# A change to a kernel

A Trainium2 kernel in raw Bass. Each change is traced through the code before it is run; then its result is given, and at the end why.

## The inputs

The reference program's inputs, by name, type and shape:

~~~text
L0_attn_x: float32 [2, 1024, 256]
L0_attn_slope_rate: float32 [16, 1, 1]
L0_attn_W_qkvu: float32 [1024, 256]
L0_attn_W_out: float32 [256, 256]
L0_ffn_wg: float32 [8, 256]
L0_ffn_sh_gate: float32 [512, 256]
L0_ffn_sh_up: float32 [512, 256]
L0_ffn_sh_down: float32 [256, 512]
L0_ffn_ex_gate: float32 [8, 512, 256]
L0_ffn_ex_up: float32 [8, 512, 256]
L0_ffn_ex_down: float32 [8, 256, 512]
L0_c: float32 [2, 256]
L0_wmod: float32 [256, 1536]
~~~

## The kernel

This version passes the check below. Parts that the changes do not touch are left out, as marked.

~~~python
import numpy as np
from contextlib import ExitStack
import concourse.bass as bass
from concourse import mybir
P = 128
B, S, D = 2, 1024, 256
KD = D // P
NH, DH = 16, 16
HP = P // DH
NT = B * S // P
NC = S // P
NE, FF, NSH = 8, 512, 8
KF = FF // P
TOP = 2
PIECE = KD * FF
NPIECE = 3
SLOT = 2 * NPIECE * PIECE
SHARED_AT = NE * SLOT + 4 * NH * P
NG = TOP * NT + NE - 1
ROW = 2 * D + 4
ACC = B * S + P
LN_EPS, RMS_EPS = 1e-5, 1e-6
QSTRIDE = 4
XPOOL = 3
RT_PICKED, RT_DONE = 17, 35
def build(nc, t):
    f32, bf16, i32, u32 = mybir.dt.float32, mybir.dt.bfloat16, mybir.dt.int32, mybir.dt.uint32
    ALU, ACT, AX = mybir.AluOpType, mybir.ActivationFunctionType, mybir.AxisListType
    ctx = ExitStack()
    with ctx:
        def sb(name, shape, dt=f32):
            return ctx.enter_context(nc.sbuf_tensor(name, shape, dt))
        def sem(name):
            return ctx.enter_context(nc.semaphore(name))
# ... lines 35 to 37 left out
        def in_att(n):
            at[0] += n
            return att[:, at[0] - n:at[0]]
        qT = in_att(KD * B * S).rearrange("p (k n) -> p k n", k=KD)
        uT = in_att(KD * B * S).rearrange("p (k n) -> p k n", k=KD)
# ... lines 43 to 76 left out
        tmp = sb("tmp", [P, 11 * 2 * D + D + ROW - 2 * D])
        used = [0]
        def carve(n, dt=f32):
            words = n if dt == f32 else n // 2
            used[0] += words
            return tmp[:, used[0] - words:used[0]] if dt == f32 else tmp[:, used[0] - words:used[0]].bitcast(dt)
        def two(n=D):
            return carve(2 * n).rearrange("p (a n) -> p a n", a=2)
        def two_t():
            return carve(2 * D).rearrange("p (a k n) -> p a k n", a=2, k=KD)
        xn = two()
        carve(ROW - 2 * D)
# ... lines 89 to 102 left out
        def stage(x, q):
            if isinstance(x, int):
                at_ = (x + 1) * SLOT + 2 * q * PIECE
                return wx[:, at_:at_ + 2 * PIECE].bitcast(f32)
            return wx[:].bitcast(f32)[:, bass.ds((x + 1) * (SLOT // 2) + q * PIECE, PIECE)]
        early_stage = qT.rearrange("p k n -> p (k n)")
        rt = wqkvu[:].rearrange("p k n -> p (k n)")
        rused = [0]
        def route(n, dt=f32):
            rused[0] += n
            a = rt[:, rused[0] - n:rused[0]]
            return a if dt == f32 else a.bitcast(dt)
        def route3(dt=f32):
            return route(NT * NE, dt).rearrange("p (t e) -> p t e", t=NT)
        lm, ex, pr, eq, pick, m1, m2, pr2, pos = (route3() for _ in range(9))
        gbw = [rt[:, i * D:(i + 1) * D] for i in range(2)]
# ... lines 119 to 125 left out
        slot_f = route(NG)
        slot_of = sb("slot_of", [1, NG], i32)
        wrow = sb("wrow", [P, B, NG])
        zer = sb("zer", [P, 2])
        dst_i = sb("dst_i", [P, NG], u32)
        ustrict = sb("ustrict", [P, P], bf16)
        onesb = sb("onesb", [P, P], bf16)
        rev = sb("rev", [P, NE])
        tok1 = sb("tok1", [P, NT])
        dummy = sb("spare", [P, 1])
        jt = sb("jt", [1, NG])
        cbc = h2s[:].rearrange("p t d -> p (t d)").bitcast(f32)[:, KD * 6 * D:KD * (6 * D + B * P)].rearrange(
            "p (k b n) -> p k b n", k=KD, b=B)
        wout = h2s[:].rearrange("p t d -> p (t d)").bitcast(f32)[:, KD * (6 * D + B * P):KD * (7 * D + B * P)].rearrange(
            "p (k n) -> p k n", k=KD)
        def diag_ap(t_, k):
            flat = t_.rearrange("p h n -> p (h n)")
            n0 = k * HP * P
            part = flat[:, n0:n0 + HP * P]
            return bass.AP(part.tensor, part.offset, [part.ap[0], [P + DH, HP], [1, DH]])
        ps = ctx.enter_context(nc.psum_tensor("ps", [P, 8, 512], f32))
        tabs = h2T.rearrange("p a k n -> p (a k n)")
        lag, causal, posn = tabs[:, 0:P], tabs[:, P:2 * P], tabs[:, 2 * P:3 * P + 1]
        early = sd.rearrange("p j h n -> p (j h n)").rearrange("p (a b c n) -> p a b c n", a=2, b=B, c=2)
        sgn, mag = early[:, 0], early[:, 1]
        def half(bank, at, n=P):
            return ps[:, bank, at:at + n]
        names = ("x w c mod z0 z1 lz v0 a0 v1 a1 v2 p2 v3 mc mr vm va st mv sdv rs nm xn tp he "
                 "qkp kh qkr qe ue "
                 "vp vr vb kp kd qd s sdm sg oe u umm kvv in_ sq y a r0 r x1 bs mv2 sd2 rc2 nm2 xn2 ha h h2 hi lo "
                 "tb hte lg le out cc ccb ge "
                 "cva cvd cvp fill ws wh wl rt rex rp sc1 sc2 mt2 "
                 "xt xe g u2 sl hh hi2 lo2 ht he2 yd ye acc gw gy meta0").split()
        s = {n: sem("s_" + n) for n in names}
        s_xg = [sem(f"s_xg{i}") for i in range(2)]
        s_st = [sem(f"s_st{i}") for i in range(2)]
        s_ld = [sem(f"s_ld{q}") for q in range(NPIECE)]
        s_qb = [sem(f"s_qb{i}") for i in range(2)]
        block = ctx.enter_context(nc.Block())
        def late(c, b, k):
            if k == 1:
                c, b = (c - 1, 1) if b == 0 else (c, 0)
            elif k == 2:
                c = c - 1
            if isinstance(c, int) and not (0 <= c < NC):
                return None
            return 2 * c + b, c + NC * b, b
        def steps(eng, step, ahead=None):
            for c in range(2):
                for b in range(2):
                    step(c, b)
            with eng.Fori(2, NC) as c:
                for b in range(2):
                    step(c, b)
            step(NC, 0)
            if ahead:
                ahead()
            step(NC, 1)
        def wait(eng, name, value):
            if not isinstance(value, int) or value > 0:
                eng.wait_ge(s[name] if isinstance(name, str) else name, value)
        def loop(eng, count, body):
            body(0)
            with eng.Fori(1, count) as i:
                body(i)
        def cols(tile):
            return bass.ts(tile, P)
        NF = NT + NG
        LO, MID, HI = 6, NT - 2, NT + 4
        LAST = HI + (NF - HI - 2) // 2 * 2
        def attention_over(e):
            e.wait_ge(s["le"], NT)
            e.wait_ge(s["lo"], NT)
            e.wait_ge(s["kvv"], KD * NT)
        def pipeline(eng, step, between=None, begin=-1):
            for f in range(-1, LO):
                if f >= begin:
                    step(f, f % 2)
                if between:
                    between(f)
            with eng.Fori(LO, MID, 2) as f:
                for j in range(2):
                    step(f + j, j, False)
            for f in range(MID, HI):
                step(f, f % 2)
            with eng.Fori(HI, LAST, 2) as f:
                for j in range(2):
                    step(f + j, j, True)
            for f in range(LAST, NF + 3):
                step(f, f % 2)
        def tile_at(f, k, p, routed):
            if isinstance(f, int):
                g = f - k
                return (g, g % 2, g >= NT) if 0 <= g < NF else None
            return f - k, (p - k) % 2, routed
        def inner_free(e, g, routed):
            if routed and not (isinstance(g, int) and g < NT + 2):
                wait(e, "ht", g - NT - 1)
            else:
                wait(e, "yd", g - 1)
        def place(g, p):
            c = (g - p) // 2
            return c + NC * p
        def weights(part, low):
            return low * NPIECE * PIECE + part * PIECE
        @block.sync
        def _(e):
            xin = t["x"].rearrange("(t p) d -> p t d", p=P)
            for g in range(4):
                e.dma_start(xres[:, 4 * g:4 * g + 4, :], xin[:, 4 * g:4 * g + 4, :]).then_inc(s["x"], 16)
            for q in range(NPIECE):
                e.dma_start(early_stage[:, q * PIECE:(q + 1) * PIECE], t["wexp"][NSH, :, q, :]).then_inc(s["ws"], 16)
            e.wait_ge(s["z0"], 2)
            zeros = qbd[0].rearrange("p k h n -> p (k h n)").bitcast(u32)
            rows = t["xg"].rearrange("(j p) d -> p j d", p=P)
            per = KD * HP * P * 2 // ROW
            nfill = 0
            for j in range(0, NG, per):
                m = min(per, NG - j)
                e.dma_start(rows[:, j:j + m, :], zeros[:, 0:m * ROW // 2].rearrange("p (j d) -> p j d", j=m)).then_inc(s["fill"], 16)
                nfill += 16
            e.dma_start(t["acc"][B * S:ACC, :], zeros[:, 0:D].bitcast(f32)).then_inc(s["fill"], 16)
            e.wait_ge(s["fill"], nfill + 16)
            def step(c, b):
                me = late(c, b, 0)
                if me is None:
                    return
                n, tile, _ = me
                if isinstance(c, int) and n == 0:
                    e.wait_ge(s["qe"], 2 * KD * NT // QSTRIDE)
                    e.wait_ge(s["z0"], 2)
                wait(e, "sg", 4 * n - 4)
                for h in range(HP):
                    rows = slice(h * DH, (h + 1) * DH)
                    e.dma_start(qbd[b][rows, :, h, :], qT[rows, :, cols(tile)]).then_inc(s_qb[b], 16)
            steps(e, step)
            def load_expert(x):
                for q in range(NPIECE):
                    if x:
                        e.wait_ge(s_ld[q], 16 * x)
                    e.dma_start(stage(x, q), t["wexp"][x, :, q, :]).then_inc(s_ld[q], 16)
            def load_rows(g, p, routed):
                if routed:
                    row = g - NT if isinstance(g, int) else e.snap(g - NT)
                    if isinstance(g, int) and g < NT + 2:
                        e.wait_ge(s["xe"], g - 1)
                    else:
                        wait(e, "meta0", g - 2 - NT + 1)
                    e.dma_start(xg[p].bitcast(u32).unsqueeze(1),
                                t["xg"].rearrange("(j p) d -> p j d", p=P)[:, bass.ds(row, 1), :]).then_inc(s_xg[p], 16)
                else:
                    if isinstance(g, int) and g < 2:
                        e.wait_ge(s["lo"], g + 1)
                        e.wait_ge(s["tp"], NT)
                    wait(e, "xe", g - 1)
                    e.dma_start(xg[p][:, 0:2 * D].unsqueeze(1), h2s[:, bass.ds(place(g, p), 1), 0:2 * D]).then_inc(s_xg[p], 16)
            def store_shared(g, p):
                wait(e, "ye", g + 1)
                e.dma_start(t["acc"][0:B * S, :].rearrange("(t p) d -> p t d", p=P)[:, bass.ds(place(g, p), 1), :],
                            yb[p].unsqueeze(1)).then_inc(s_st[p], 16)
            load_rows(0, 0, False)
            load_rows(1, 1, False)
            e.wait_ge(s["kh"], NT)
            e.wait_ge(s["qd"], NT)
            e.wait_ge(s["y"], NT)
            e.wait_ge(s["sg"], 4 * NT)
            load_expert(0)
            load_expert(1)
            e.wait_ge(s["lo"], NT)
            for x in range(NE):
                for g in range(2 * x + 2, 2 * x + 4):
                    if g < NT:
                        load_rows(g, g % 2, False)
                for g in range(2 * x - 4, 2 * x - 2):
                    if g >= 0:
                        store_shared(g, g % 2)
                if x + 2 < NE:
                    load_expert(x + 2)
            e.wait_ge(s["sc1"], 16 * NT)
            e.wait_ge(s["sc2"], 16 * NT)
            for g, done in ((0, 4), (1, 3), (2, None), (3, 2), (4, 1), (5, None)):
                load_rows(NT + g, g % 2, True)
                if done:
                    store_shared(NT - done, done % 2)
            end = NF - (NF - NT) % 2
            with e.Fori(NT + 6, end, 2) as g:
                for j in range(2):
                    load_rows(g + j, j, True)
            for g in range(end, NF):
                load_rows(g, g % 2, True)
            e.wait_ge(s["acc"], 16 * NG)
            for i in range(2):
                half_rows = slice(i * S, (i + 1) * S)
                e.dma_start(t["out"][half_rows, :], t["acc"][half_rows, :]).then_inc(s["out"], 16)
            e.wait_ge(s["out"], 32)
        @block.gpsimd
        def _(e):
            for b in range(2):
                e.memset(qbd[b], 0.0).then_inc(s["z0"], 1)
            for b in range(2):
                e.memset(vbd[b], 0.0).then_inc(s["z1"], 1)
            e.memset(kv, 0.0).then_inc(s["z1"], 1)
            for q in range(NPIECE):
                e.wait_ge(s["wh"], q + 1)
                at_ = SHARED_AT
                e.tensor_tensor(wx[:, at_ + weights(q, 1):at_ + weights(q, 1) + PIECE],
                                early_stage[:, q * PIECE:(q + 1) * PIECE],
                                wx[:, at_ + weights(q, 0):at_ + weights(q, 0) + PIECE], ALU.subtract).then_inc(s["wl"], 1)
            def step(c, b):
                if (me := late(c, b, 0)) is not None:
                    n, tile, _ = me
                    if isinstance(c, int) and n == 0:
                        e.wait_ge(s["qe"], 2 * KD * NT // QSTRIDE)
                        e.wait_ge(s["ue"], KD * NT // QSTRIDE)
                        e.wait_ge(s["p2"], 1)
                    wait(e, "sg", 4 * n - 4)
                    e.tensor_copy(kh[b], khT[:, :, cols(tile)]).then_inc(s["kh"], 1)
                    e.tensor_tensor(qdec[:, b], qT[:, :, cols(tile)], dq[:, :, :], ALU.mult).then_inc(s["qd"], 1)
                if (me := late(c, b, 1)) is not None:
                    n, tile, p = me
                    wait(e, "oe", n + 1)
                    if isinstance(c, int) and n == 0:
                        e.wait_ge(s["ue"], KD * NT // QSTRIDE)
                    wait(e, "a", n - 1)
                    e.tensor_tensor(yT[:, p], oT[:, p], uT[:, :, cols(tile)], ALU.mult).then_inc(s["y"], 1)
                if (me := late(c, b, 2)) is not None:
                    n, tile, p = me
                    wait(e, "xn2", n + 1)
                    e.tensor_tensor(xn2[:, p], xn2[:, p], modr[:, p, 2], ALU.mult).then_inc(s["ha"], 1)
                    wait(e, "ha", n + 1)
                    wait(e, "tb", n - 1)
                    wait(e, "hi", n - 1)
                    e.tensor_tensor(h2[:, p], xn2[:, p], modr[:, p, 1], ALU.add).then_inc(s["h2"], 1)
                    wait(e, "hi", n + 1)
                    wait(e, "h2", n + 1)
                    e.tensor_tensor(h2s[:, bass.ds(tile, 1), D:2 * D], h2[:, p:p + 1, :],
                                    h2s[:, bass.ds(tile, 1), 0:D], ALU.subtract).then_inc(s["lo"], 1)
            steps(e, step)
            attention_over(e)
            e.memset(dst_i[:], 0)
            def split_low(x):
                q = NPIECE - 1
                e.wait_ge(s["cva"], NPIECE * (x + 1))
                wait(e, "cvp", x)
                at_ = x * SLOT
                e.tensor_tensor(wx[:, at_ + weights(q, 1):at_ + weights(q, 1) + PIECE], stage(x, q),
                                wx[:, at_ + weights(q, 0):at_ + weights(q, 0) + PIECE], ALU.subtract).then_inc(s["cvp"], 1)
            def dispatch(which, tiles):
                for n in tiles:
                    e.indirect_dma_start(t["xg"], bass.IndirectOffsetOnAxis(ap=(idx1, idx2)[which][:, n:n + 1], axis=0),
                                         h2s[:, n, :].bitcast(u32), None).then_inc(s[("sc1", "sc2")[which]], 16)
# ... lines 377 to 394 left out
        def _(e):
# ... lines 396 to 399 left out
            NCONST = 144
# ... lines 401 to 481 left out
            def split_high(x, q):
                wait(e, "cvd", NPIECE * x)
                e.wait_ge(s_ld[q], 16 * x + 16)
                e.activation(wx[:, bass.ds(x * SLOT + weights(q, 0), PIECE)], stage(x, q), ACT.Copy).then_inc(s["cva"], 1)
            def step(f, p, routed=None):
                if (y := tile_at(f, 2, p, routed)) and y[2]:
                    g, q, _ = y
                    wait(e, "ht", g - NT + 1)
                    if not isinstance(g, int) or g >= NT + 2:
                        wait(e, "yd", g - 1)
                    e.activation(hsT[q], ps[:, 5, :].bitcast(bf16), ACT.Copy).then_inc(s["he2"], 1)
                if (y := tile_at(f, 2, p, routed)) and y[2]:
                    g, q, _ = y
                    wait(e, "meta0", g - NT + 1)
                    if not isinstance(g, int) or g >= NT + 2:
                        wait(e, "ye", g - 1)
                    e.activation(gbw[q].unsqueeze(1), modr[:, 0, 3:4, :], ACT.Copy,
                                 scale=wrow[:, 0, bass.ds(g - NT, 1)]).then_inc(s["gw"], 1)
                if (y := tile_at(f, 0, p, routed)):
                    g, q, _ = y
                    shared = not y[2]
                    wait(e, "g", g + 1)
                    wait(e, "hh", g - 1)
                    e.activation(sg[q], ps[:, 1 + 2 * q, :], ACT.Silu).then_inc(s["sl"], 1)
                    if shared and q == 1:
                        split_high((g - 1) // 2, 2)
                    elif shared and not (isinstance(g, int) and g == 0):
                        split_high(g // 2, 0)
                    wait(e, "hh", g + 1)
                    inner_free(e, g, y[2])
                    if isinstance(g, int) and g == 0:
                        e.wait_ge(s["a"], NT)
                    e.activation(hs[q][:, 0:FF], hf[q], ACT.Copy).then_inc(s["hi2"], 1)
                    if shared and q == 0 and not (isinstance(g, int) and g == 0):
                        split_high(g // 2, 1)
            def ahead():
                e.wait_ge(s["u"], NT)
                e.wait_ge(s["in_"], NT)
                step(-1, 1)
                step(0, 0)
            def extra(f):
                if f == -1:
                    e.wait_ge(s["rt"], 2)
                    e.activation(ex, lm, ACT.Exp).then_inc(s["rex"], 1)
                if f == 0:
                    split_high(0, 0)
                    split_high(0, 1)
            steps(e, step_attention, ahead)
            pipeline(e, step, extra, begin=1)
        @block.vector
        def _(e):
# ... lines 533 to 559 left out
            def normalise(i):
                for j in range(2):
                    n = 2 * i + j
                    wait(e, "tp", n - 1)
                    e.tensor_scalar(xn[:, j:j + 1, :], xres[:, bass.ds(n, 1), :], rs1[:, 1, bass.ds(n, 1)],
                                    rs1[:, 2, bass.ds(n, 1)], ALU.mult, ALU.add).then_inc(s["xn"], 1)
# ... lines 566 to 596 left out
            def scores(n, j):
                wait(e, "s", 4 * n + j + 1)
                wait(e, "sg", 4 * n + j - 3)
                e.tensor_tensor(sd[:, j], ps[:, 2 + j % 2, :].rearrange("p (h n) -> p h n", h=4),
                                decay[:, 4 * j:4 * j + 4, :], ALU.mult).then_inc(s["sdm"], 1)
# ... lines 602 to 642 left out
                        e.scalar_tensor_tensor(out=kv[:, p, k, :], in0=kv[:, p, k, :], scalar=bdec[:, k:k + 1],
                                               in1=um[:, k, :], op0=ALU.mult, op1=ALU.add).then_inc(s["kvv"], 1)
                if pr is not None:
                    wait(e, "nm2", m + 1)
                    wait(e, "h2", m - 1)
                    e.tensor_scalar(xn2[:, q:q + 1, :], xres[:, bass.ds(mt, 1), :], rs2[:, q, 3:4], rs2[:, q, 4:5],
                                    ALU.mult, ALU.add).then_inc(s["xn2"], 1)
            count = [0]
            def link(ins):
                ins.then_inc(s["rt"], 1)
                count[0] += 1
                e.wait_ge(s["rt"], count[0])
            def over(a):
                return a.unsqueeze(2).to_broadcast([P, NT, NE])
            def routing():
                revb = rev[:, :].unsqueeze(1).to_broadcast([P, NT, NE])
                yield link(e.tensor_reduce(mx, logit[:], AX.X, ALU.max))
                yield link(e.tensor_tensor(lm, logit[:], over(mx), ALU.subtract))
                e.wait_ge(s["rex"], 1)
                yield link(e.tensor_reduce(sm, ex, AX.X, ALU.add))
                yield link(e.reciprocal(rsm, sm))
                yield link(e.tensor_tensor(pr, ex, over(rsm), ALU.mult))
                def first_largest(probs, largest, mark, onehot):
                    yield link(e.tensor_reduce(largest, probs, AX.X, ALU.max))
                    yield link(e.tensor_tensor(eq, probs, over(largest), ALU.is_equal))
                    yield link(e.tensor_tensor(pick, eq, revb, ALU.mult))
                    yield link(e.tensor_reduce(mark, pick, AX.X, ALU.max))
                    yield link(e.tensor_tensor(onehot, revb, over(mark), ALU.is_equal))
                yield from first_largest(pr, p1, f1, m1)
                yield link(e.scalar_tensor_tensor(out=pr2, in0=m1, scalar=-2.0, in1=pr, op0=ALU.mult, op1=ALU.add))
                yield from first_largest(pr2, p2, f2, m2)
                yield link(e.tensor_tensor(picked, m1.rearrange("p t e -> p (t e)"), m2.rearrange("p t e -> p (t e)"), ALU.add))
                yield link(e.tensor_tensor(den, p1, p2, ALU.add))
                yield link(e.reciprocal(rden, den))
                meta = h2s[:, :, 2 * D:ROW].bitcast(f32)
                e.tensor_tensor(meta[:, :, 0], p1, rden, ALU.mult)
                e.tensor_copy(meta[:, :, 1], tok1[:])
                e.tensor_tensor(pool_w2[:, :, 0], p2, rden, ALU.mult)
                yield link(e.tensor_copy(pool_w2[:, :, 1], tok1[:]))
                e.wait_ge(s["rp"], 1)
                yield link(e.tensor_scalar(tiles_i, half(5, NT * NE, NE), float(P - 1), None, ALU.add))
                yield link(e.tensor_scalar(tiles_s, tiles_i, 7, None, ALU.arith_shift_right))
                yield link(e.tensor_copy(tiles_f, tiles_s))
                yield link(e.tensor_tensor_scan(tiles_end, ones[:, 0:NE], tiles_f, 0.0, ALU.mult, ALU.add))
                yield link(e.tensor_tensor(base, tiles_end, tiles_f, ALU.subtract))
                yield link(e.tensor_scalar(base, base, float(P), None, ALU.mult))
                yield link(e.tensor_tensor(pos, half(5, 0, NT * NE).rearrange("p (t e) -> p t e", t=NT),
                                     base.unsqueeze(1).to_broadcast([P, NT, NE]), ALU.add))
                yield link(e.tensor_tensor(eq, pos, m1, ALU.mult))
                e.tensor_reduce(mx, eq, AX.X, ALU.add)
                yield link(e.tensor_tensor(pick, pos, m2, ALU.mult))
                yield link(e.tensor_reduce(sm, pick, AX.X, ALU.add))
                e.tensor_copy(idx1, mx)
                yield link(e.tensor_copy(idx2, sm))
                yield link(e.tensor_tensor(gej[0:1], jt[:, :].unsqueeze(2).to_broadcast([1, NG, NE]),
                                     tiles_end[0:1].unsqueeze(1).to_broadcast([1, NG, NE]), ALU.is_ge))
                yield link(e.tensor_reduce(slot_f[0:1], gej[0:1], AX.X, ALU.add))
                yield link(e.tensor_scalar(slot_f[0:1], slot_f[0:1], float(NE - 1), float(SLOT), ALU.min, ALU.mult))
                yield link(e.tensor_copy(slot_of[:], slot_f[0:1]))
                assert count[0] == RT_DONE, count[0]
            def split_low(x, q):
                wait(e, "cvd", NPIECE * x)
                e.wait_ge(s["cva"], NPIECE * x + q + 1)
                if q == 1:
                    wait(e, "cvp", min(x, XPOOL) if isinstance(x, int) else XPOOL)
                e.tensor_tensor(wx[:, bass.ds(x * SLOT + weights(q, 1), PIECE)], stage(x, q),
                                wx[:, bass.ds(x * SLOT + weights(q, 0), PIECE)], ALU.subtract).then_inc(
                                    s["cvd"], 2 if q == 1 and isinstance(x, int) and x < XPOOL else 1)
            def step(f, p, routed=None):
                if (y := tile_at(f, -1, p, routed)):
                    g, q, _ = y
                    wait(e, "xt", g + 1)
                    wait(e, "u2", g - 1)
                    e.tensor_copy(xT[q].bitcast(u32), ps[:, 0, 0:D].bitcast(u32)).then_inc(s["xe"], 1)
                if (y := tile_at(f, -1, p, routed)) and y[2]:
                    g, q, _ = y
                    m = xg[q][:, 2 * D:ROW].bitcast(f32)
                    j = bass.ds(g - NT, 1)
                    wait(e, s_xg[q], 8 * (g - q) + 16)
                    wait(e, "meta0", g - NT)
                    e.tensor_scalar(zer[:, 0:1], m[:, 1:2], 0.0, dummy[:, 0:1], ALU.is_equal, ALU.mult).then_inc(s["ge"], 1)
                    e.tensor_scalar(wrow[:, 1, j], m[:, 1:2], float(S), m[:, 0:1], ALU.is_gt, ALU.mult).then_inc(s["ge"], 1)
                    wait(e, "ge", 2 * (g - NT + 1))
                    e.tensor_tensor(wrow[:, 0, j], m[:, 0:1], wrow[:, 1, j], ALU.subtract)
                    e.scalar_tensor_tensor(out=dst_i[:, j], in0=m[:, 1:2], scalar=-1.0, in1=zer[:, 0:1],
                                           op0=ALU.add, op1=ALU.add).then_inc(s["meta0"], 1)
                if (y := tile_at(f, 1, p, routed)):
                    g, q, _ = y
                    wait(e, "hi2", g + 1)
                    e.tensor_tensor(hs[q][:, FF:2 * FF], hf[q], hs[q][:, 0:FF], ALU.subtract).then_inc(s["lo2"], 1)
                if (y := tile_at(f, 0, p, routed)):
                    g, q, _ = y
                    shared = not y[2]
                    if shared and q == 1:
                        split_low((g - 1) // 2, 1)
                    wait(e, "u2", g + 1)
                    wait(e, "sl", g + 1)
                    e.tensor_tensor(hf[q], ps[:, 2 + 2 * q, :], sg[q], ALU.mult).then_inc(s["hh"], 1)
                    if shared and q == 0 and not (isinstance(g, int) and g == 0):
                        split_low(g // 2, 0)
                    if shared and q == 1 and not (isinstance(g, int) and g < 2 * XPOOL):
                        split_low((g - 1) // 2, 2)
                if (y := tile_at(f, 3, p, routed)):
                    g, q, _ = y
                    if y[2]:
                        r = g - NT
                        wait(e, "gw", r + 1)
                        e.scalar_tensor_tensor(out=gbw[q].unsqueeze(1), in0=modr[:, 1, 3:4, :], scalar=wrow[:, 1, bass.ds(r, 1)],
                                               in1=gbw[q].unsqueeze(1), op0=ALU.mult, op1=ALU.add).then_inc(s["gy"], 1)
                        wait(e, "yd", g + 1)
                        wait(e, "gy", g + 1)
                        if isinstance(g, int) and g < NT + 2:
                            e.wait_ge(s_st[q], 16 * NT // 2)
                        else:
                            wait(e, "acc", 16 * (g - 2 - NT + 1))
                        e.tensor_tensor(yb[q], ps[:, 6 + q, 0:D], gbw[q], ALU.mult).then_inc(s["ye"], 1)
                    else:
                        wait(e, s_st[q], 8 * (g - q))
                        wait(e, "yd", g + 1)
                        if isinstance(g, int) and g == 0:
                            e.wait_ge(s["h2"], NT)
                        e.tensor_tensor(yb[q], ps[:, 6 + q, 0:D], modr[:, q, 3, :], ALU.mult).then_inc(s["gy"], 1)
                        wait(e, "gy", g + 1)
                        e.tensor_tensor(yb[q].unsqueeze(1), yb[q].unsqueeze(1), xres[:, bass.ds(place(g, q), 1), :],
                                        ALU.add).then_inc(s["ye"], 1)
            def ahead():
                e.wait_ge(s["u"], NT)
                e.wait_ge(s["in_"], NT)
                e.wait_ge(s["kvv"], KD * NT)
                step(-1, 1)
                step(0, 0)
            steps(e, step_attention, ahead)
            attention_over(e)
            e.wait_ge(s["cc"], 64)
            todo = routing()
            share = {-1: 8, 0: 9, 1: 6, 2: 6, 3: 6, 4: 2, 5: 2}
            def extra(f):
                for _ in range(share[f]):
                    next(todo, None)
                if f == 0:
                    split_low(0, 0)
            pipeline(e, step, extra, begin=1)
            assert not list(todo)
        @block.tensor
        def _(e):
            e.wait_ge(s["mod"], 16)
            e.wait_ge(s["a0"], 1)
            for a in range(2):
                for k in range(KD):
                    for kk in range(KD):
                        ins = e.matmul(half(6, (a * KD + k) * B, B), wmod[:, kk, (a * KD + k) * P:(a * KD + k + 1) * P],
                                       cs[:, kk, :], start=kk == 0, stop=kk == KD - 1)
            ins.then_inc(s["mr"], 1)
            e.wait_ge(s["ccb"], 1)
            for b in range(B):
                for a in range(2):
                    for kk in range(KD):
                        ins = e.matmul(ps[:, 2 + 2 * b + a, :], cbc[:, kk, b, :],
                                       wmod[:, kk, 2 * D + 512 * a:2 * D + 512 * (a + 1)], start=kk == 0, stop=kk == KD - 1)
            ins.then_inc(s["mr"], 1)
            def turn(i):
                for j in range(2):
                    n = 2 * i + j
                    e.wait_ge(s["xn"], n + 1)
                    wait(e, "he", n - 1)
                    for k in range(KD):
                        ins = e.transpose(half(j, k * P), xn[:, j, k * P:(k + 1) * P], ident[:])
                    ins.then_inc(s["tp"], 1)
            loop(e, NT // 2, turn)
            e.wait_ge(s["w"], 48)
            e.wait_ge(s["he"], NT)
            e.wait_ge(s["vm"], 3 * B)
            def project(g):
                for j in range(3 * KD):
                    if not isinstance(g, int):
                        if j < 2 * KD:
                            e.wait_ge(s["qe"], 2 * KD * g - 2 * KD + j + 1)
                        else:
                            e.wait_ge(s["ue"], KD * g - KD + (j - 2 * KD) + 1)
                    col = j * P if j < 2 * KD else 3 * D + (j - 2 * KD) * P
                    for kk in range(KD):
                        ins = e.matmul(ps[:, j, :], wqkvu[:, kk, col:col + P], hT[:, kk, bass.ts(g, QSTRIDE * P)],
                                       start=kk == 0, stop=kk == KD - 1)
                    ins.then_inc(s["qkp"], 1)
            loop(e, NT // QSTRIDE, project)
            e.wait_ge(s["qe"], 2 * KD * NT // QSTRIDE)
            e.wait_ge(s["ue"], KD * NT // QSTRIDE)
            e.wait_ge(s["v3"], B)
            def qk(n, tile, p, j):
                wait(e, "sdm", 4 * n + j - 1)
                if j == 0:
                    wait(e, s_qb[p], 16 * HP * (tile - NC * p + 1))
                k = j // 2
                e.matmul(ps[:, 2 + j % 2, :], kh[p][:, k, :],
                         qbd[p][:, k, 4 * (j % 2):4 * (j % 2) + 4, :].rearrange("p h n -> p (h n)"),
                         start=True, stop=True).then_inc(s["s"], 1)
            def inter(n, p, k):
                if k == 0:
                    wait(e, "oe", n)
                    wait(e, "qd", n + 1)
                    wait(e, "kvv", KD * (n - 1))
                ins = e.matmul(half(5, k * P), kv[:, p, k, :], qdec[:, p, k, :], start=True, stop=False)
                if k == 1:
                    ins.then_inc(s["in_"], 1)
            def values(n, p, j):
                wait(e, "sdm", 4 * n + j + 1)
                k = j // 2
                for h in range(4):
                    ins = e.matmul(half(5, k * P), vbd[p][:, 4 * j + h, :], sd[:, j, h, :],
                                   start=False, stop=j % 2 == 1 and h == 3)
                ins.then_inc(s["sg"], 1)
            def step_attention(c, b):
# ... lines 855 to 897 left out
                        ins = e.matmul(half(6, k * P), kdec[:, p, k * P:(k + 1) * P], vtok[:, p, k * P:(k + 1) * P],
                                       start=True, stop=True)
                    ins.then_inc(s["u"], 1)
                    inter(n, p, 1)
                    values(n, p, 2)
                    values(n, p, 3)
                if pp is not None:
                    wait(e, "hte", m2 + 1)
                    for k in range(KD):
                        ins = e.matmul(half(4, D), h2T[:, q2, k, :], wg[:, k, :], start=k == 0, stop=k == KD - 1)
                    ins.then_inc(s["lg"], 1)
            def turn_rows(g, p, routed):
                wait(e, s_xg[p], 8 * (g - p) + 16)
                wait(e, "xe", g)
                for m in range(4):
                    ins = e.transpose(ps[:, 0, 0:D].bitcast(bf16)[:, m * P:(m + 1) * P], xg[p][:, m * P:(m + 1) * P], identb[:])
                ins.then_inc(s["xt"], 1)
            def slot(g, routed):
                if not routed:
                    return SHARED_AT
                return e.value_load(slot_of[0:1, bass.ds(g - NT, 1)], min_val=0, max_val=(NE - 1) * SLOT)
            PASSES = ((0, 0), (0, 1), (1, 0))
            def gate_up(g, p, routed):
                at_ = slot(g, routed)
                wait(e, "xe", g + 1)
                for part, name, free in ((0, "g", "sl"), (1, "u2", "hh")):
                    wait(e, free, g - 1)
                    n = 0
                    if not routed:
                        for m in range(KF):
                            for n in range(3 * KD):
                                k, (a, w) = n // 3, PASSES[n % 3]
                                off = at_ + weights(part, w) + k * FF + m * P
                                ins = e.matmul(half(1 + 2 * p + part, m * P), wx[:, off:off + P],
                                               xT[p][:, (2 * a + k) * P:(2 * a + k + 1) * P],
                                               start=n == 0, stop=n == 3 * KD - 1)
                        ins.then_inc(s[name], 1)
                        continue
                    for k in range(KD):
                        for a, w in PASSES:
                            ins = e.matmul(ps[:, 1 + 2 * p + part, :], xT[p][:, (2 * a + k) * P:(2 * a + k + 1) * P],
                                           wx[:, bass.ds(at_ + weights(part, w) + k * FF, FF)],
                                           start=n == 0, stop=n == 3 * KD - 1)
                            n += 1
                    ins.then_inc(s[name], 1)
            def turn_inner(g, p):
                wait(e, "lo2", g + 1)
                wait(e, "he2", g - NT)
                for m in range(2 * KF):
                    ins = e.transpose(ps[:, 5, :].bitcast(bf16)[:, m * P:(m + 1) * P], hs[p][:, m * P:(m + 1) * P], identb[:])
                ins.then_inc(s["ht"], 1)
            def down(g, p, routed):
                at_ = slot(g, routed)
                inner = hsT[p] if routed else hs[p]
                if routed:
                    wait(e, "he2", g - NT + 1)
                else:
                    wait(e, "lo2", g + 1)
                wait(e, "ye", g - 1)
                n = 0
                for k in range(KF):
                    for a, w in PASSES:
                        ins = e.matmul(ps[:, 6 + p, 0:D], inner[:, (KF * a + k) * P:(KF * a + k + 1) * P],
                                       wx[:, bass.ds(at_ + weights(2, w) + k * D, D)],
                                       start=n == 0, stop=n == 3 * KF - 1)
                        n += 1
                ins.then_inc(s["yd"], 1)
            def step(f, p, routed=None):
                late_rows = isinstance(f, int) and f == NT - 1
                if (y := tile_at(f, -1, p, routed)) and not late_rows:
                    turn_rows(*y)
                if (y := tile_at(f, 0, p, routed)):
                    if isinstance(f, int) and f == NT:
                        e.wait_ge(s["cvd"], NPIECE * NE)
                        e.wait_ge(s["cvp"], XPOOL)
                        e.wait_ge(s["rt"], RT_DONE)
                    gate_up(*y)
                if (y := tile_at(f, 2, p, routed)):
                    down(*y)
                if (y := tile_at(f, 1, p, routed)) and y[2]:
                    turn_inner(y[0], y[1])
                if late_rows:
                    turn_rows(NT, NT % 2, True)
            def rank(f):
                if f != 1:
                    return
                e.wait_ge(s["rt"], RT_PICKED)
                e.matmul(half(5, 0, NT * NE), ustrict[:], picked, start=True, stop=False, skip_group_check=True)
                for k in range(1, NT):
                    e.matmul(half(5, k * NE, (NT - k) * NE), onesb[:], picked[:, 0:(NT - k) * NE],
                             start=False, stop=False, skip_group_check=True)
                for k in range(NT):
                    ins = e.matmul(half(5, NT * NE, NE), onesb[:], picked[:, k * NE:(k + 1) * NE],
                                   start=False, stop=k == NT - 1, skip_group_check=True)
                ins.then_inc(s["rp"], 1)
            def ahead():
                e.wait_ge(s["vr"], 3 * NT)
                e.wait_ge(s["kd"], NT)
                e.wait_ge(s["sdm"], 4 * NT)
                step(-1, 1)
                step(0, 0)
            steps(e, step_attention, ahead)
            attention_over(e)
            e.wait_ge(s["x1"], NT)
            pipeline(e, step, rank, begin=1)
def constants():
    f = np.float32
    m = np.arange(P)
    same = (m[:, None] // DH == m[None, :] // DH).astype(f)
    return dict(
        lag=np.maximum(m[None, :] - m[:, None], 0).astype(f),
        causal=(m[None, :] >= m[:, None]).astype(f),
        posn=np.concatenate([np.tile(m + 1, (P, 1)), (P - 1 - m)[:, None]], 1).astype(f),
        headm=np.stack([same] * KD, 1),
        ident=np.eye(P, dtype=f),
        ones=np.ones((P, P), f),
        rev=np.tile(NE - np.arange(NE), (P, 1)).astype(f),
        tok1=(np.arange(NT)[None, :] * P + m[:, None] + 1).astype(f),
        dummy=(B * S + 1 + m)[:, None].astype(f),
        jt=np.arange(NG)[None, :].astype(f),
    )
def layout(i):
    def rows(w):
        return np.ascontiguousarray(w.reshape(-1, P, w.shape[-1]).transpose(1, 0, 2))
    slope = i["L0_attn_slope_rate"].reshape(NH)
    a = dict(
        x=i["L0_attn_x"].reshape(B * S, D),
        cT=rows(i["L0_c"].T),
        slr=np.ascontiguousarray(np.broadcast_to(slope, (P, NH))),
        slc=np.ascontiguousarray(np.repeat(slope, DH).reshape(KD, P).T),
        wmod=rows(i["L0_wmod"]),
        wqkvu=rows(i["L0_attn_W_qkvu"].T),
        wout=rows(i["L0_attn_W_out"].T),
    )
    a["wg"] = np.zeros((P, KD, P), np.float32)
    a["wg"][:, :, 0:NE] = rows(i["L0_ffn_wg"].T)
    gate = [*i["L0_ffn_ex_gate"], i["L0_ffn_sh_gate"]]
    up = [*i["L0_ffn_ex_up"], i["L0_ffn_sh_up"]]
    down = [*i["L0_ffn_ex_down"], i["L0_ffn_sh_down"]]
    a["wexp"] = np.stack([np.stack([rows(w.T).reshape(P, PIECE) for w in three], 1)
                          for three in zip(gate, up, down)])
    a.update(constants())
    return a
def kernel(**inputs):
    import concourse.bacc as bacc
    from concourse.bass_utils import run_bass_kernel_spmd
    nc = bacc.Bacc("TRN2", target_bir_lowering=False, num_devices=1)
    arrays = layout({k: np.asarray(v) for k, v in inputs.items()})
    t = {n: nc.dram_tensor("in_" + n, a.shape, mybir.dt.from_np(a.dtype), kind="ExternalInput").ap()
         for n, a in arrays.items()}
    t["xg"] = nc.dram_tensor("dispatched", [NG * P, ROW // 2], mybir.dt.uint32).ap()
    t["acc"] = nc.dram_tensor("expert_sum", [ACC, D], mybir.dt.float32).ap()
    t["out"] = nc.dram_tensor("out", [B * S, D], mybir.dt.float32, kind="ExternalOutput").ap()
    build(nc, t)
    r = run_bass_kernel_spmd(nc, [{"in_" + n: a for n, a in arrays.items()}], core_ids=[0])
    return r.results[0]["out"].reshape(B, S, D)
~~~

## The check

Each version is built for the chip and then run in the instruction-level simulator with its race detector on. The run must end, and the outputs must be finite and agree with the reference within bounds. A version can fail by a data race, a semaphore race, a deadlock, NaN or inf, wrong values, a read of memory that it has not written, or a refusal by the build. The simulator fills memory that was never written with NaN and refuses most reads of bytes that still belong to an earlier tile.

## Change 1, to the kernel above

~~~diff
--- before.py
+++ after.py
@@ -218,6 +218,8 @@
                 g = f - k
                 return (g, g % 2, g >= NT) if 0 <= g < NF else None
             return f - k, (p - k) % 2, routed
+        def late_rows(f):
+            return isinstance(f, int) and f == NT - 1
         def inner_free(e, g, routed):
             if routed and not (isinstance(g, int) and g < NT + 2):
                 wait(e, "ht", g - NT - 1)
@@ -303,7 +305,7 @@
                     load_expert(x + 2)
             e.wait_ge(s["sc1"], 16 * NT)
             e.wait_ge(s["sc2"], 16 * NT)
-            for g, done in ((0, 4), (1, 3), (2, None), (3, 2), (4, 1), (5, None)):
+            for g, done in ((0, None), (1, None), (2, 4), (3, 3), (4, 2), (5, 1)):
                 load_rows(NT + g, g % 2, True)
                 if done:
                     store_shared(NT - done, done % 2)
@@ -708,7 +710,7 @@
                 e.tensor_tensor(wx[:, bass.ds(x * SLOT + weights(q, 1), PIECE)], stage(x, q),
                                 wx[:, bass.ds(x * SLOT + weights(q, 0), PIECE)], ALU.subtract).then_inc(
                                     s["cvd"], 2 if q == 1 and isinstance(x, int) and x < XPOOL else 1)
-            def step(f, p, routed=None):
+            def take_rows(f, p, routed):
                 if (y := tile_at(f, -1, p, routed)):
                     g, q, _ = y
                     wait(e, "xt", g + 1)
@@ -726,6 +728,9 @@
                     e.tensor_tensor(wrow[:, 0, j], m[:, 0:1], wrow[:, 1, j], ALU.subtract)
                     e.scalar_tensor_tensor(out=dst_i[:, j], in0=m[:, 1:2], scalar=-1.0, in1=zer[:, 0:1],
                                            op0=ALU.add, op1=ALU.add).then_inc(s["meta0"], 1)
+            def step(f, p, routed=None):
+                if not late_rows(f):
+                    take_rows(f, p, routed)
                 if (y := tile_at(f, 1, p, routed)):
                     g, q, _ = y
                     wait(e, "hi2", g + 1)
@@ -765,6 +770,8 @@
                         wait(e, "gy", g + 1)
                         e.tensor_tensor(yb[q].unsqueeze(1), yb[q].unsqueeze(1), xres[:, bass.ds(place(g, q), 1), :],
                                         ALU.add).then_inc(s["ye"], 1)
+                if late_rows(f):
+                    take_rows(f, p, routed)
             def ahead():
                 e.wait_ge(s["u"], NT)
                 e.wait_ge(s["in_"], NT)
@@ -963,8 +970,7 @@
                         n += 1
                 ins.then_inc(s["yd"], 1)
             def step(f, p, routed=None):
-                late_rows = isinstance(f, int) and f == NT - 1
-                if (y := tile_at(f, -1, p, routed)) and not late_rows:
+                if (y := tile_at(f, -1, p, routed)) and not late_rows(f):
                     turn_rows(*y)
                 if (y := tile_at(f, 0, p, routed)):
                     if isinstance(f, int) and f == NT:
@@ -976,7 +982,7 @@
                     down(*y)
                 if (y := tile_at(f, 1, p, routed)) and y[2]:
                     turn_inner(y[0], y[1])
-                if late_rows:
+                if late_rows(f):
                     turn_rows(NT, NT % 2, True)
             def rank(f):
                 if f != 1:
~~~

### Trace

1. The hunks in order.
   - A builder-level helper `late_rows(f)` is added. It is true only for the Python integer f = NT-1 = 15.
   - The sync queue's table becomes load16, load17, load18, store12, load19, store13, load20, store14, load21, store15. It touches `xg`, `yb`, DRAM `acc`, `s_xg` and `s_st`.
   - On Vector, the row intake (the `xT` copy, `zer`, `wrow`, `dst_i`; increments of `xe`, `ge`, `meta0`) becomes `take_rows`.
   - `step` calls it first, except at f = 15, where it runs last.
   - On Tensor, the local `late_rows` becomes the shared function, at two uses.

2. Names. Could a leftover local shadow the new function in Tensor's `step`? The assignment `late_rows = isinstance(...)` is removed, and both uses now read `late_rows(f)`. In a `Fori` trip f is not an integer, so the call returns False before comparing. NT = 2*1024/128 = 16, MID = 14 and HI = 20, so f = 15 falls in the unrolled range 14..19 and the late branch is really built. `take_rows` uses only its own y, g, q, m and j, and each remaining block of `step` reassigns y before using it. `tile_at(15, -1, ...)` gives (16, 0, True), so both halves of the intake run for tile 16, exactly once. This closes.

3. Vector at f = 15, new order. It makes lo2 of tile 14, then `split_low(7, 1)`, then hf of tile 15 after u2 >= 16 and sl >= 16, then `split_low(7, 2)`. Output of tile 12 follows after yd >= 13 and s_st[0] >= 96. Last comes intake of tile 16 after xt >= 17 and u2 >= 15. Can anything before the intake need the intake? u2 = 16 comes from `gate_up(15)`, which needs xe >= 16; tile 15 gave that at f = 14. sl = 16 needs g = 16 and hh >= 14. yd = 13 is `down(12)`, in Tensor's f = 14. The store count 96 needs stores 0, 2, ..., 10; store 10 belongs to the x = 7 trip of the sync loop, ahead of the changed table. None needs xe = 17 or meta0 = 1.

4. Tensor around the same point. At f = 15 it runs `gate_up(15)` (hh >= 14), `down(13)` (lo2 >= 14, ye >= 12), then `turn_rows(16)` (s_xg[0] >= 144, xe >= 16). All Vector values needed come from f <= 14. At f = 16 `turn_rows(17)` waits for xe >= 17, which Vector gives at the end of f = 15. `gate_up(16)` also waits for cvd >= 24, cvp >= 3 and rt >= 35. The last Vector split, `split_low(7, 2)`, precedes the late intake. `down(14)` needs lo2 >= 15 and ye >= 13, both in Vector's f = 15. Scalar's `split_high(7, 2)` waits cvd >= 21, which is expert 6's total, made earlier. No cycle.

5. Buffers of the moved intake. PSUM bank 0 holds tile 16's transpose: Tensor writes it after xe >= 16, Vector reads it after xt >= 17, and the next write waits for xe >= 17. `xT[0]` was last read by `gate_up(14)`, closed by u2 >= 15. For tile 17, at the start of f = 16, bank 0 is closed by xt >= 18 and `xT[1]` by u2 >= 16. `zer` is rewritten only after meta0 >= 1, and `wrow[:, 1]` and `zer` are waited on through ge before use. Thus the two consecutive intakes carry their own waits. The code between the old and new positions touches hs, hf, wx and yb, none shared with the intake.

6. The sync table by hand. Is some load held behind a store that needs that load?
   - load16: xe >= 15. load17: xe >= 16. Both are met by the end of Vector's f = 14 intake, apart from the dispatch waits sc1 and sc2. Part of the gpsimd code is left out, but its routing inputs finish by f = 5.
   - load18: meta0 >= 1, end of Vector f = 15.
   - store12: ye >= 13, earlier in f = 15.
   - load19: meta0 >= 2, start of f = 16. store13: ye >= 14, end of f = 16.
   - load20: meta0 >= 3, start of f = 17, needing load18 only. store14: ye >= 15, end of f = 17, needing store12.
   - load21: meta0 >= 4, start of f = 18, needing load19. store15: ye >= 16, end of f = 18, needing store13.

7. The reverse direction: Vector's need for stores. Tile 13 at f = 16 needs s_st[1] >= 96, stores 1..11, already issued. Tile 14 at f = 17 needs s_st[0] >= 112, store12. Tile 15 at f = 18 needs s_st[1] >= 112, store13. Routed tile 16 at f = 19 needs s_st[0] >= 128, store14; load20 ahead of store14 needs only f = 17. Tile 17 at f = 20 needs s_st[1] >= 128, store15; load21 ahead of it needs only f = 18. The following `Fori` starts at load22 with meta0 >= 5, from Vector's f = 19. Every dependency runs backward in f.

8. Overwrites and shared semaphores. load16 overwrites `xg[0]`, last transposed for tile 14, and xe >= 15 follows that transpose. load18 overwrites tile 16's rows after meta0 >= 1, which Vector raises on the last instruction of that intake. The Trainium skill's DMA page warns that two DMAs in flight on one semaphore can satisfy a wait early. Here a second load on s_xg[p] is issued only after the first was consumed, and a second store on s_st[q] only after ye, which waited for the earlier count. No early match.

9. DRAM `acc`. Could a routed scatter overlap a store now issued later? Tile 16's ye follows s_st[0] >= 128, which covers all even stores. Store15 is not covered by that wait, and the scatter code lies in left-out lines. Both tables leave store15 without a printed wait before the ye of tile 16, so the new order removes no wait that guarded it. Should the scatter wait for s_st[1] >= 128, store15 needs meta0 >= 4 and ye >= 16, which Vector reaches by f = 18 without any scatter; `acc` is first needed for tile 18 at f = 21. No new cycle arises.

10. Forecast. The riskiest change is placing load20 and load21 ahead of stores 14 and 15 while Vector's intake is late. It is closed by `wait(e, "meta0", g - 2 - NT + 1)`, whose values 3 and 4 come from the starts of f = 17 and 18, before Vector needs those stores. The remaining doubt is the left-out scatter code. A pass is expected.

Verdict before the run: it passes the check (chance of passing: 92 in 100).

### Result

The version failed with a data race.

~~~text
RaceCondition: Single-core race (core 0)
WRITE(tmp) without proper synchronization with prior op READ(tmp) that updates s_st1 to 128, but this WRITE only waited on s_st1 >= 112. The prior op is SDMA packets on HWDGE queue of SP (qSPDynamicHW) engines 0,1,2,3,4,5,6,7,8,9,10,11,12,13,14,15 (#203 on engine 0).
Prior Instruction I-368 :  SP DMACopy wait:S[s_ye]>=16 out=[dt.float32@expert_sum_set+491520:[[256, 128], [1, 256]]] in=[dt.float32@tmp_set+4356:[[5892, 128], [1, 256]]] queue=qSPDynamicHW mode=Copy oob_is_err=True cce_op=AluOpType.bypass single_packet=False ant_dge_precooked=True  update:S[s_st1]+=16
Current Instruction I-2586 : DVE TensorTensor wait:S[s_acc]>=R[DVE_tmp_2583] out=[dt.float32@tmp_set+4356:[[5892, 128], [1, 256]]] in=[dt.float32@ps_set+3584:[[4096, 128], [1, 256]], dt.float32@wqkvu_set+256:[[2048, 128], [1, 256]]] op=AluOpType.mult  update:S[s_ye]++1
~~~

## Trying a fix

I-368 is store15: offset 491520 is row 1920, `yb[1]` its source, and it raises s_st1 to 128. I-2586 is Vector's output multiply of tile 17 into `yb[1]`. HI is 20, so f = 20 is a loop trip: `g` is no integer and the code waits on `acc` (count 0), not on `s_st`. The last wait there was tile 15's, 112. Before, store15 preceded load21, whose rows Vector awaits at the start of f = 20; in one ring a later packet's write follows an earlier one's read. The entry `(5, 1)` puts store15 behind load21 and removes that cover. A repair must order store15 before tile 17's write. Tile 16 at f = 19 is the only printed user of the integer branch; waiting there for both counts keeps the new table.

~~~diff
--- before.py
+++ after.py
@@ -758,5 +758,6 @@
                         wait(e, "gy", g + 1)
                         if isinstance(g, int) and g < NT + 2:
-                            e.wait_ge(s_st[q], 16 * NT // 2)
+                            for i in range(2):
+                                e.wait_ge(s_st[i], 16 * NT // 2)
                         else:
                             wait(e, "acc", 16 * (g - 2 - NT + 1))
~~~

Vector now sees s_st1 at 128 at f = 19, before tile 17's write at f = 20. Store15 needs ye >= 16, and load21 ahead of it needs meta0 >= 4; Vector reaches both in f = 18, so no cycle appears. Each parity has eight stores, so 128 is its final count and no uncounted increment follows. The doubt left is the omitted scatter code, though `ye` of tile 16 now follows every store. Chance of passing: 90 in 100.

The patched version passed the check.

The pass confirms that Vector's wait for both store counts before tile 16's output closes the reported race and builds no deadlock; the patched version was not run on a chip. It cures the fault and keeps the new table. It asks slightly more order than the reported race needs (whether the left-out scatter needs it cannot be told from the printed lines): tile 16 writes `yb[0]`, yet now also waits for store15, which reads `yb[1]`, so that overlap is given up.

## Why change 1 failed

The Trainium skill's DMA page gives the rule: on one engine's queue, a later descriptor's completion means that earlier ones have finished reading, though not writing. Before the change, the intake wait s_xg[1] >= 176 therefore protected the source of store15 without naming its semaphore. On a chip nothing orders the overwrite after the store's read, so tile 15's output could be corrupted (not run).

The trace in hindsight. Step 7 is false: "Tile 17 at f = 20 needs s_st[1] >= 128, store15." It assumed that `g < NT + 2` decides the branch, without checking `isinstance(g, int)` at that f. Step 2 had already noted that the unrolled range is 14..19, so f = 20 is a loop trip. Of the routed tiles, only tile 16, at f = 19, takes the store wait.

Given that, asking who protects `yb[1]` would have led to load21's position behind store15 in the old table, which the diff swaps. Step 8 checked `xg` and the shared semaphores but never followed the rewrite of `yb` by the routed tiles. Step 9 looked only at DRAM `acc`; its conditional about a scatter needing s_st[1] >= 128 did not lead back to `yb`.

Step 10 rests on the same error as step 7. Vector did wait for store14 at f = 19, but it had no wait for store15 at f = 20. The patched version supplies one at f = 19.

To carry over. When DMAs on one queue are reordered, check whether a wait on a later load was what covered an earlier store's read of its buffer. For each explicit wait behind `isinstance(g, int)`, compute whether the tile in question falls in an unrolled trip or a `Fori` trip.
